# A change to a kernel

A Trainium2 kernel in raw Bass. Each change is traced through the code before it is run; then its result is given, and at the end why.

## The inputs

From the reference program:

~~~python
kernel_name = 'mk_flamingo_gated_d1_seqx_r4_5f485a'
~~~

The reference program's inputs, by name, type and shape:

~~~text
x: float32 [4, 512, 1024]
ctx_4096: float32 [4, 64, 1024]
g_xattn: float32 [1]
g_ffn: float32 [1]
L0_xattn_Wq: float32 [4096, 1024]
L0_xattn_Wk: float32 [1024, 1024]
L0_xattn_Wv: float32 [1024, 1024]
L0_xattn_Wd: float32 [1024, 4096]
L0_ffn_w_gate: float32 [512, 1024]
L0_ffn_s_wgate: float32 [512]
L0_ffn_w_up: float32 [512, 1024]
L0_ffn_s_wup: float32 [512]
L0_ffn_w_down: float32 [1024, 512]
L0_ffn_s_wdown: float32 [1024]
L0_ffn_inv_gate: float32 [1024]
L0_ffn_inv_up: float32 [1024]
L0_ffn_inv_inter: float32 [512]
~~~

## The kernel

This version passes the check below. Parts that the changes do not touch are left out, as marked.

~~~python
from contextlib import ExitStack
import numpy as np
import concourse.bass as bass
from concourse import mybir
F32 = mybir.dt.float32
F32R = mybir.dt.float32r
BF16 = mybir.dt.bfloat16
ACT = mybir.ActivationFunctionType
ALU = mybir.AluOpType
AX_X = mybir.AxisListType.X
P = 128
BATCH, SEQ, DIM = 4, 512, 1024
HEADS, KV_HEADS, HD, KEYS = 32, 8, 128, 64
FFN = 512
HALVES = 2
EC = DIM // P
FC = FFN // P
HTOK = BATCH * SEQ // HALVES
HTILES = HTOK // P
TILES = HALVES * HTILES
PTILES = SEQ // P
HKEYS = BATCH * KEYS // HALVES
PAIRS = HEADS // 2
UPP = HTILES // 2
GROUPS = KV_HEADS
UPG = 2 * UPP
UNITS = PAIRS * UPP
CH = 512
KVC = 256
KVB = 2 * DIM // KVC
SMALL = 3 * KVB + 12
GAP = 19328 - 17408 - 1024 - 18
SCALE = float(HD) ** -0.5
EPS = 1e-5
MAGIC = 12582912.0
QMAX = 127.0
LIMIT = 10.0
MASKED = -3.0e38
C_ID, C_COS, C_SIN, C_MASK, C_KCOS, C_KSIN = 0, 128, 128 + 4 * 128, 128 + 8 * 128, 192 + 8 * 128, 320 + 8 * 128
C_ATT = C_KCOS
C_ALL = C_KSIN + 128
def constants():
# ... lines 43 to 48 left out
    t[:, C_ID:C_ID + P] = np.eye(P, dtype=f)
    t[:, C_COS:C_SIN] = cos.reshape(PTILES, P, HD).transpose(1, 0, 2).reshape(P, -1)
    t[:, C_SIN:C_MASK] = sin.reshape(PTILES, P, HD).transpose(1, 0, 2).reshape(P, -1)
    t[:, C_MASK:C_KCOS] = np.where(np.arange(KEYS)[None, :] <= np.arange(P)[:, None], 0.0, MASKED)
    t[:, C_KCOS:C_KSIN] = np.tile(cos[:KEYS], (2, 1))
    t[:, C_KSIN:] = np.tile(sin[:KEYS], (2, 1))
    return t
def gated_block(nc, x, ctx_t, g_att, g_ffn, wq_t, wk_t, wv_t, wd_t, wg_t, wu_t, wo_t,
                s_gate, s_up, s_down, inv_gate, inv_up, inv_inter, consts, out):
    kv_dram = nc.dram_tensor("kv_scratch", (HALVES * GROUPS, P, 4, HKEYS), F32, kind="Internal").ap()
    x1_dram = nc.dram_tensor("x1_scratch", (TILES, P, DIM), F32, kind="Internal").ap()
    root = ExitStack()
    with root:
        def sem(name):
            return root.enter_context(nc.semaphore(name))
        def sb(stack, name, shape, dt):
            return stack.enter_context(nc.sbuf_tensor(name, [P] + shape, dt))
        cst = sb(root, "cst", [C_ATT], F32)
        eps = sb(root, "eps", [1], F32)
# ... lines 68 to 76 left out
        psum = root.enter_context(nc.psum_tensor("psum", [P, 8 * CH], F32))
        def bank(b, n=1):
            return psum[:, b * CH:(b + n) * CH]
        with ExitStack() as s:
            kcst = sb(s, "kcst", [C_ALL - C_ATT], F32)
            ctx = sb(s, "ctx", [EC, BATCH * KEYS], F32)
            ctx_hi = sb(s, "ctx_hi", [EC, BATCH * KEYS], F32R)
            ctx_lo = sb(s, "ctx_lo", [EC, BATCH * KEYS], F32R)
            kv_w = sb(s, "kv_w", [2, EC, KVC], F32)
            kv_hi = sb(s, "kv_hi", [2, EC, KVC], F32R)
            kv_lo = sb(s, "kv_lo", [2, EC, KVC], F32R)
            kv_a = sb(s, "kv_a", [KVC], F32)
            kv_b = sb(s, "kv_b", [KVC], F32)
            kv_all = sb(s, "kv_all", [2, GROUPS, 2, BATCH * KEYS], F32R)
        with ExitStack() as s:
            pt_hi = sb(s, "pt_hi", [2, 2, P], F32R)
            pt_lo = sb(s, "pt_lo", [2, 2, P], F32R)
            with ExitStack() as over:
                xp_a = sb(over, "xp_a", [2, DIM], F32)
            vw_hi = sb(s, "vw_hi", [2, 2, DIM], F32R)
            with ExitStack() as over:
                xp_b = sb(over, "xp_b", [2, DIM], F32)
            vw_lo = sb(s, "vw_lo", [2, 2, DIM], F32R)
            k_t = sb(s, "k_t", [2, HKEYS], F32R)
            v_t = sb(s, "v_t", [2, HKEYS + KEYS], F32R)
            q_hi = sb(s, "q_hi", [4, P], F32R)
            q_lo = sb(s, "q_lo", [4, P], F32R)
            prob = sb(s, "prob", [4, KEYS], F32)
            xt_hi = sb(s, "xt_hi", [EC, HTOK], F32R)
            xt_lo = sb(s, "xt_lo", [EC, HTOK], F32R)
            wq_hi = sb(s, "wq_hi", [2, EC * 256], F32R)
            wq_lo = sb(s, "wq_lo", [2, EC * 256], F32R)
            wd_hi = sb(s, "wd_hi", [4, CH], F32R)
            wd_lo = sb(s, "wd_lo", [4, CH], F32R)
            wq_st = sb(s, "wq_st", [2, CH], F32)
            wd_st = sb(s, "wd_st", [2, CH], F32)
            rot = sb(s, "rot", [2, CH], F32)
            red = sb(s, "red", [3, 4], F32)
# ... lines 115 to 143 left out
            v_su = sb(s, "v_su", [FFN], F32)
# ... lines 145 to 149 left out
        kv_ps, kv_dve, kv_tp, kv_out, kv_out_lo = sem("kv_ps"), sem("kv_dve"), sem("kv_tp"), sem("kv_out"), sem("kv_out_lo")
        kv_store = sem("kv_store")
        x_in = [sem(f"x_in{t}") for t in range(HTILES)]
        xs_in = [sem("xs_in0"), sem("xs_in1")]
        xl_in = [sem(f"xl_in{t}") for t in range(HTILES)]
        part_done, stat_done, root_done, small_done, xn_done = sem("part_done"), sem("stat_done"), sem("root_done"), sem("small_done"), sem("xn_done")
        xt_ps, xt_hi_done, xt_lo_done = sem("xt_ps"), sem("xt_hi_done"), sem("xt_lo_done")
        wq_in = [sem("wq_in0"), sem("wq_in1")]
        wd_in = [sem("wd_in0"), sem("wd_in1")]
        wq_hi_done, wq_lo_done = sem("wq_hi_done"), sem("wq_lo_done")
        wd_hi_done, wd_lo_done = sem("wd_hi_done"), sem("wd_lo_done")
        k_in, v_in = sem("k_in"), sem("v_in")
        q_done, rope_mul, rope_done, qt_ps, q_hi_done, q_lo_done = sem("q_done"), sem("rope_mul"), sem("rope_done"), sem("qt_ps"), sem("q_hi_done"), sem("q_lo_done")
        s_done, mask_done, max_done, sub_done, exp_done = sem("s_done"), sem("mask_done"), sem("max_done"), sem("sub_done"), sem("exp_done")
        sum_done, rcp_done, p_done = sem("sum_done"), sem("rcp_done"), sem("p_done")
        pt_ps, pt_hi_done, pt_lo_done = sem("pt_ps"), sem("pt_hi_done"), sem("pt_lo_done")
        vw_ps, vw_hi_done, vw_lo_done = sem("vw_ps"), sem("vw_hi_done"), sem("vw_lo_done")
        o_ps, o_done = sem("o_ps"), sem("o_done")
        x1_store = sem("x1_store")
        fw_in = [sem("fw_in0"), sem("fw_in1"), sem("fw_in2")]
        fv_in, fw_done = sem("fv_in"), sem("fw_done")
        xa_in = [sem("xa_in0"), sem("xa_in1")]
# ... lines 172 to 181 left out
        Q_BANK, T_BANK, S_BANK, O_BANK, V_BANK = 0, 2, 3, 4, 6
        scores = bank(S_BANK)[:, 0:2 * P]
# ... lines 184 to 188 left out
        def taken(tile):
            return stat_order.index(tile) + 1
        def rows_of(half, t):
            if half == 0 or t < 2 or t >= 6:
                return xn[:, t % 2, :]
            return (xp_a if t < 4 else xp_b)[:, t % 2, :]
        def w_view(t):
            return t[:, :, :].rearrange("p b (c n) -> p b c n", n=256)
        block = root.enter_context(nc.Block())
        @block.sync
        def _(sp):
            sp.dma_start(ctx[:, :, :], ctx_t).then_inc(ctx_in, 16)
            def stat_rows(t):
                if t >= 2:
                    sp.wait_ge(part_done, taken(HTILES + t - 2))
                sp.dma_start(xn[:, t % 2, :], x[HTILES + t, :, :]).then_inc(xs_in[t % 2], 16)
            for b in range(KVB):
                w, n = (wk_t, b) if b < KVB // 2 else (wv_t, b - KVB // 2)
                if b >= 2:
                    sp.wait_ge(kv_hi_done, b - 1)
                    sp.wait_ge(kv_lo_done, b - 1)
                sp.dma_start(kv_w[:, b % 2, :, :], w[:, :, n * KVC:(n + 1) * KVC]).then_inc(kv_in[b % 2], 16)
                if b == 0:
                    sp.dma_start(cst[:, :], consts[:, 0:C_ATT]).then_inc(cst_in, 16)
# ... lines 213 to 222 left out
            stat_rows(6)
            stat_rows(7)
            for k in range(2, 4):
                sp.wait_ge(wq_hi_done, k - 1)
                sp.wait_ge(wq_lo_done, k - 1)
                sp.dma_start(wq_st[:, k % 2, :], wq_t[0, :, k * CH:(k + 1) * CH]).then_inc(wq_in[k % 2], 16)
                sp.wait_ge(wd_hi_done, k - 1)
                sp.wait_ge(wd_lo_done, k - 1)
                sp.dma_start(wd_st[:, k % 2, :], wd_t[0, :, k * CH:(k + 1) * CH]).then_inc(wd_in[k % 2], 16)
            for kind in range(2):
                sp.wait_ge(kv_out, KVB * (kind + 1))
                sp.wait_ge(kv_out_lo, KVB * (kind + 1))
                for h in range(HALVES):
                    for part in range(2):
                        sp.dma_start(kv_dram[h * GROUPS:(h + 1) * GROUPS, :, 2 * kind + part, :].rearrange("g p k -> p g k"),
                                     kv_all[:, kind, :, part, h * HKEYS:(h + 1) * HKEYS].bitcast(F32)).then_inc(kv_store, 16)
            sp.wait_ge(kv_store, 16 * 8)
            def load_v(group):
                sp.dma_start(v_t[:, :, 0:HKEYS].bitcast(F32), kv_dram[group, :, 2:4, :]).then_inc(v_in, 16)
                sp.dma_start(v_t[:, :, HKEYS:].bitcast(F32), kv_dram[group, :, 2:4, 0:KEYS]).then_inc(v_in, 16)
            def load_w(st, w, hi_done, lo_done, w_in, pair, k, pair_row):
                n = 4 * pair + k
                sp.wait_ge(hi_done, n - 1)
                sp.wait_ge(lo_done, n - 1)
                sp.dma_start(st[:, k % 2, :], w[pair_row, :, k * CH:(k + 1) * CH]).then_inc(w_in[k % 2], 16)
            load_v(0)
            for half in range(HALVES):
                with sp.Fori(0, GROUPS) as g:
                    for s in range(UPG):
                        par, dt = s // UPP, s % UPP
                        pair = half * PAIRS + g * 2 + (par + 1)
                        nxt = (g * 2 + par + 1) % PAIRS
                        load_w(wq_st, wq_t, wq_hi_done, wq_lo_done, wq_in, pair, dt, nxt)
                        if dt >= 2:
                            load_w(wd_st, wd_t, wd_hi_done, wd_lo_done, wd_in, pair, 2 * dt - 4, nxt)
                            load_w(wd_st, wd_t, wd_hi_done, wd_lo_done, wd_in, pair, 2 * dt - 3, nxt)
                        if s == 0:
                            sp.wait_ge(vw_ps, g * 8 + (half * GROUPS * 8 + 2))
                            sp.dma_start(k_t[:, :, :].bitcast(F32), kv_dram[g + half * GROUPS, :, 0:2, :]).then_inc(k_in, 16)
                        if s == 6:
                            sp.wait_ge(vw_ps, g * 8 + (half * GROUPS * 8 + 8))
                            load_v((g + (half * GROUPS + 1)) % (HALVES * GROUPS))
                if half == 0:
                    for t in range(2):
                        sp.dma_start(xn[:, t, :], x[HTILES + t, :, :]).then_inc(xl_in[t], 16)
                    sp.wait_ge(o_ps, (UNITS - UPP) * 4)
                    for t in range(2, 6):
                        dst = xp_a if t < 4 else xp_b
# ... lines 271 to 274 left out
                    for t in range(HTILES):
                        sp.wait_ge(x1_store, 16 * HTILES)
                        sp.wait_ge(part_done, TILES + t + 1)
                        sp.dma_start(acc[:, t, :], x[HTILES + t, :, :]).then_inc(x_in[t], 16)
            sp.wait_ge(q_done, HALVES * UNITS)
            for w in (wq_in, wd_in):
                for k in range(2):
                    sp.wait_ge(w[k], 16 * 2 * (HALVES * PAIRS + 1))
            sp.wait_ge(wq_hi_done, 4 * (HALVES * PAIRS + 1))
            sp.wait_ge(wq_lo_done, 4 * (HALVES * PAIRS + 1))
            sp.wait_ge(wd_hi_done, 4 * (HALVES * PAIRS + 1))
            sp.wait_ge(wd_lo_done, 4 * (HALVES * PAIRS + 1))
            for n, w in enumerate((wg_t, wu_t)):
                sp.dma_start(w_st[:, n, :], w).then_inc(fw_in[n], 16)
            sp.dma_start(w_st[:, 2, :], wo_t).then_inc(fw_in[2], 16)
            sp.wait_ge(qt_ps, HALVES * UNITS)
            for dst, src in ((v_ig, inv_gate), (v_iu, inv_up), (v_sd, s_down), (v_ii, inv_inter), (v_sg, s_gate), (v_su, s_up)):
                sp.dma_start(dst[:, :], src.partition_broadcast(P)).then_inc(fv_in, 16)
            sp.wait_ge(x1_store, TILES * 16)
            sp.wait_ge(part_done, 2 * TILES)
            sp.wait_ge(v_in, 32 * (HALVES * GROUPS + 1))
            for k in range(2):
                sp.dma_start(xa[:, k, :], x1_dram[k, :, :]).then_inc(xa_in[k], 16)
            def run(i, todo, there):
                for s in todo:
                    if there(s):
                        sp.wait_ge(y_done, i * 2 + (s + 1))
                        sp.dma_start(xa[:, s % 2, :], x1_dram[(i * 2 + (s + 2)) % TILES, :, :]).then_inc(xa_in[s % 2], 16)
                    if there(s - 2):
                        if there(s - 4):
                            sp.wait_ge(sum2_done, i * 2 + (s - 3))
                        sp.dma_start(xb[:, s % 2, :], x1_dram[i * 2 + (s - 2), :, :]).then_inc(xb_in[s % 2], 16)
                    if there(s - 3):
                        sp.wait_ge(sum2_done, i * 2 + (s - 2))
                        sp.dma_start(out[i * 2 + (s - 3), :, :], res[:, (s - 3) % 2, :]).then_inc(out_store[(s - 3) % 2], 16)
# ... lines 310 to 317 left out
        def _(pe):
            def three(dst, a_hi, a_lo, b_hi, b_lo, start, stop):
                pe.matmul(dst, a_hi, b_hi, start=start, stop=False)
                pe.matmul(dst, a_hi, b_lo, start=False, stop=False)
                return pe.matmul(dst, a_lo, b_hi, start=False, stop=stop)
            pe.wait_ge(ctx_hi_done, 1)
            pe.wait_ge(ctx_lo_done, 1)
            pe.wait_ge(cst_in, 16)
            def kv_turn(m):
                pe.wait_ge(kv_dve, m + 1)
                if m >= 2:
                    pe.wait_ge(kv_out, m - 1)
                    pe.wait_ge(kv_out_lo, m - 1)
                for j in range(2):
                    ins = pe.transpose(bank(2 + m % 2)[:, j * P:(j + 1) * P], kv_a[:, j * P:(j + 1) * P], ident)
                ins.then_inc(kv_tp, 1)
            for b in range(KVB):
                pe.wait_ge(kv_hi_done, b + 1)
                pe.wait_ge(kv_lo_done, b + 1)
                for kt in range(2):
                    m = 2 * b + kt
                    for ec in range(EC):
                        cols = slice(kt * P, (kt + 1) * P)
                        ins = three(bank(m % 2)[:, 0:KVC], ctx_hi[:, ec, cols], ctx_lo[:, ec, cols],
                                    kv_hi[:, b % 2, ec, :], kv_lo[:, b % 2, ec, :], ec == 0, ec == EC - 1)
                    ins.then_inc(kv_ps, 1)
                    if m >= 1:
                        kv_turn(m - 1)
            kv_turn(2 * KVB - 1)
            for half in range(HALVES):
                for t in range(HTILES):
# ... lines 349 to 352 left out
                    for ec in range(EC):
                        ins = pe.transpose(bank(6 * (t % 2), 2)[:, ec * P:(ec + 1) * P],
                                           rows_of(half, t)[:, ec * P:(ec + 1) * P], ident)
                    ins.then_inc(xt_ps, 1)
                pe.wait_ge(xt_hi_done, half * HTILES + HTILES)
                pe.wait_ge(xt_lo_done, half * HTILES + HTILES)
                def run(base, pair0, todo, there):
                    def queries(s, part):
                        par, dt = (s // UPP) % 2, s % UPP
                        t, e0 = part // 2, 4 * (part % 2)
                        if part == 0:
# ... lines 364 to 366 left out
                            if there(s - 2):
                                pe.wait_ge(rope_mul, base + (s - 1))
                        cols = slice((2 * dt + t) * P, (2 * dt + t + 1) * P)
                        dst = bank(Q_BANK + s % 2)[:, t * 256:(t + 1) * 256]
# ... lines 371 to 373 left out
                        if part == 3:
                            ins.then_inc(q_done, 1)
                    def turn_queries(n):
                        pe.wait_ge(rope_done, base + (n + 1))
                        for j in range(4):
                            ins = pe.transpose(bank(T_BANK)[:, j * P:(j + 1) * P], rot[:, 0, j * P:(j + 1) * P], ident)
                        ins.then_inc(qt_ps, 1)
                    def score(n):
                        bl = (n % UPP) // 2
                        if n % UPG == 0:
                            pe.wait_ge(k_in, (base + n) * 2 + 16)
                        pe.wait_ge(q_hi_done, base + (n + 1))
                        pe.wait_ge(q_lo_done, base + (n + 1))
                        for t in range(2):
                            for hd in range(2):
                                at = hd if bl == 0 else 1 - hd
                                keys = slice(bl * KEYS, (bl + 1) * KEYS)
                                ins = three(scores[:, t * P + at * KEYS:t * P + (at + 1) * KEYS], q_hi[:, 2 * t + hd, :],
                                            q_lo[:, 2 * t + hd, :], k_t[:, 0, keys], k_t[:, 1, keys], True, True)
                        ins.then_inc(s_done, 1)
                    def turn_probs(n):
                        pe.wait_ge(p_done, base + (n + 1))
                        for t in range(2):
                            ins = pe.transpose(p_turned[:, t * P:(t + 1) * P],
                                               prob[:, 2 * t:2 * t + 2, :].rearrange("p a b -> p (a b)"), ident)
                        ins.then_inc(pt_ps, 1)
                    def outputs(n, c):
                        par, bl, t, nn = (n // UPP) % 2, (n % UPP) // 2, c // 2, c % 2
                        if c == 0:
                            pe.wait_ge(pt_hi_done, base + (n + 1))
                            pe.wait_ge(pt_lo_done, base + (n + 1))
                            if n % UPP == 0:
                                pe.wait_ge(vw_hi_done, (pair0 + n // UPP) * 8 + 8)
                                pe.wait_ge(vw_lo_done, (pair0 + n // UPP) * 8 + 8)
                        if there(n - 1) or c >= 2:
                            pe.wait_ge(o_done, (base + n) * 4 + (c - 1))
                        cols = slice(nn * CH, (nn + 1) * CH)
                        three(bank(O_BANK + c % 2), pt_hi[:, n % 2, t, :], pt_lo[:, n % 2, t, :],
                              vw_hi[:, par, bl, cols], vw_lo[:, par, bl, cols], True, True).then_inc(o_ps, 1)
                    def values(s, hd):
                        par, n = (s // UPP) % 2, s % UPP
                        k = 2 * n + hd
                        if s % UPG == 0 and hd == 0:
                            pe.wait_ge(v_in, (base + s) * 4 + 32)
                        pe.wait_ge(wd_hi_done, (pair0 + s // UPP) * 4 + (k + 1))
                        pe.wait_ge(wd_lo_done, (pair0 + s // UPP) * 4 + (k + 1))
# ... lines 420 to 423 left out
                        three(bank(V_BANK + hd), v_t[:, 0, keys], v_t[:, 1, keys], wd_hi[:, k, :],
                              wd_lo[:, k, :], True, True).then_inc(vw_ps, 1)
                    for s in todo:
                        q, v = there(s), there(s) and s % UPP < 2
# ... lines 428 to 457 left out
            def ffn(i, todo, there):
                for s in todo:
# ... lines 460 to 467 left out
                    if there(s - 1):
# ... lines 469 to 474 left out
                        for ec in range(EC):
                            ins = pe.matmul(bank(5), qu[:, 1 - k, ec, :], wu[:, ec, :], start=(ec == 0), stop=(ec == EC - 1))
                        ins.then_inc(gu_ps, 1)
                    if there(s - 2):
                        pe.wait_ge(ci_done, i * 2 + (s - 1))
                        if there(s - 3):
                            pe.wait_ge(r_done, i * 2 + (s - 2))
                        for c in range(FC):
                            ins = pe.transpose(bank(6)[:, c * P:(c + 1) * P], xi[:, k, c * P:(c + 1) * P], ident)
                        ins.then_inc(ti_ps, 1)
                    if there(s):
                        pe.wait_ge(cg_done, i * 2 + (s + 1))
                        for ec in range(EC):
                            ins = pe.transpose(bank(0, 2)[:, ec * P:(ec + 1) * P], xg[:, k, ec * P:(ec + 1) * P], ident)
                        ins.then_inc(tg_ps, 1)
                        pe.wait_ge(cu_done, i * 2 + (s + 1))
                        for ec in range(EC):
                            ins = pe.transpose(bank(2, 2)[:, ec * P:(ec + 1) * P], xu[:, k, ec * P:(ec + 1) * P], ident)
                        ins.then_inc(tu_ps, 1)
            pe.wait_ge(fw_done, 3)
            ffn(0, range(4), lambda n: n >= 0)
            with pe.Fori(2, TILES // 2) as i:
                ffn(i, range(2), lambda n: True)
            ffn(0, range(TILES, TILES + 3), lambda n: n < TILES)
        @block.scalar
        def _(act):
            act.wait_ge(gate_in, 32)
            act.activation(gates[:, :], gates[:, :], ACT.Tanh).then_inc(gate_done, 1)
            act.wait_ge(ctx_in, 16)
            act.activation(ctx_hi[:, :, :], ctx[:, :, :], ACT.Copy).then_inc(ctx_hi_done, 1)
            def kv_copy(m):
                b, kt = m // 2, m % 2
                g0 = 2 * (b % (KVB // 2))
                act.wait_ge(kv_tp, m + 1)
                act.activation(kv_all[:, b // (KVB // 2), g0:g0 + 2, 0, kt * P:(kt + 1) * P],
                               bank(2 + m % 2)[:, 0:KVC].rearrange("p (g k) -> p g k", g=2), ACT.Copy).then_inc(kv_out, 1)
            def split_wq(slot, k, count):
                act.wait_ge(wq_in[k % 2], count * 16)
                act.activation(wq_hi[:, slot, k * CH:(k + 1) * CH], wq_st[:, k % 2, :], ACT.Copy).then_inc(wq_hi_done, 1)
            def split_wd(k, count):
                act.wait_ge(wd_in[k % 2], count * 16)
                act.activation(wd_hi[:, k, :], wd_st[:, k % 2, :], ACT.Copy).then_inc(wd_hi_done, 1)
            for b in range(KVB):
                act.wait_ge(kv_in[b % 2], 16 * (b // 2 + 1))
                if b >= 2:
                    act.wait_ge(kv_ps, 2 * (b - 1))
                act.activation(kv_hi[:, b % 2, :, :], kv_w[:, b % 2, :, :], ACT.Copy).then_inc(kv_hi_done, 1)
                if b >= 2:
                    kv_copy(2 * (b - 2))
                    kv_copy(2 * (b - 2) + 1)
            for m in range(2 * KVB - 4, 2 * KVB):
                kv_copy(m)
            for k in range(4):
                split_wq(0, k, k // 2 + 1)
                split_wd(k, k // 2 + 1)
            act.wait_ge(eps_set, 1)
            def root(n):
                act.wait_ge(stat_done, TILES * n)
                act.activation(newton[:, 0, :], mv[:, :, 1], ACT.Sqrt, bias=eps[:, 0:1]).then_inc(root_done, 1)
            root(1)
            act.wait_ge(kv_store, 16 * 8)
            for half in range(HALVES):
                for t in range(HTILES):
                    act.wait_ge(xt_ps, half * HTILES + t + 1)
                    act.activation(xt_hi[:, :, t * P:(t + 1) * P],
                                   bank(6 * (t % 2), 2).rearrange("p (c n) -> p c n", c=EC), ACT.Copy).then_inc(xt_hi_done, 1)
                def run(base, pair0, todo, there):
                    def copy_values(s, hd):
                        par, n = (s // UPP) % 2, s % UPP
                        if n == 0 and hd == 0 and there(s - UPG):
                            act.wait_ge(o_ps, (base + (s - UPP)) * 4)
                        act.wait_ge(vw_ps, (pair0 + s // UPP) * 4 + (2 * n + hd + 1))
                        cols = slice(n * CH, (n + 1) * CH)
                        for bl in range(2):
                            rows = slice(64 * ((hd + bl) % 2), 64 * ((hd + bl) % 2) + 64)
                            act.activation(vw_hi[rows, par, bl, cols], bank(V_BANK + hd)[rows, :], ACT.Copy).then_inc(vw_hi_done, 1)
                    for s in todo:
                        par, dt = (s // UPP) % 2, s % UPP
# ... lines 553 to 555 left out
                        if there(s):
                            if dt == 0 and there(s - UPP):
                                act.wait_ge(q_done, base + s)
                            split_wq(1 - par, dt, nxt * 2 + (dt // 2 + 1))
                        if there(s) and dt >= 2:
                            for k in (2 * dt - 4, 2 * dt - 3):
                                act.wait_ge(vw_ps, (pair0 + s // UPP) * 4 + (k + 1))
                                split_wd(k, nxt * 2 + (k // 2 + 1))
                        if there(s - 2):
                            act.wait_ge(pt_ps, base + (s - 1))
                            act.activation(pt_hi[:, s % 2, :, :], p_turned.rearrange("p (t n) -> p t n", t=2), ACT.Copy).then_inc(pt_hi_done, 1)
                        if there(s - 1):
                            act.wait_ge(qt_ps, base + s)
                            act.activation(q_hi[:, :, :], bank(T_BANK).rearrange("p (j n) -> p j n", j=4), ACT.Copy).then_inc(q_hi_done, 1)
                        if there(s - 1):
                            act.wait_ge(sub_done, base + s)
                            act.activation(prob[:, :, :], prob[:, :, :], ACT.Exp, scale=SCALE).then_inc(exp_done, 1)
                        if there(s) and dt < 2:
                            copy_values(s, 1)
                run(half * UNITS, half * PAIRS, range(UPG), lambda n: n >= 0)
                with act.Fori(1, GROUPS) as g:
                    run(g * UPG + half * UNITS, g * 2 + half * PAIRS, range(UPG), lambda n: True)
                run(half * UNITS, half * PAIRS, range(UNITS, UNITS + 3), lambda n: n < UNITS)
# ... lines 579 to 582 left out
            act.wait_ge(fw_in[0], 16)
            act.activation(wg[:, :, :].rearrange("p c n -> p (c n)"), w_st[:, 0, :], ACT.Copy).then_inc(fw_done, 1)
            act.wait_ge(small_done, SMALL)
            def ffn(i, todo, there):
                for s in todo:
# ... lines 588 to 596 left out
                    if there(s) and s == 1 and not there(-1):
                        act.wait_ge(fw_in[2], 16)
                        act.activation(wo[:, :, :].rearrange("p c n -> p (c n)"), w_st[:, 2, :], ACT.Copy).then_inc(fw_done, 1)
                    if there(s - 3):
                        act.wait_ge(ti_ps, i * 2 + (s - 2))
                        act.activation(qi[:, (s - 3) % 2, :, :].rearrange("p c n -> p (c n)"), bank(6), ACT.Copy, bias=-MAGIC).then_inc(qi_done, 1)
                    if there(s - 1):
                        act.wait_ge(tg_ps, i * 2 + s)
# ... lines 605 to 623 left out
            def lower(dst, full, hi, done):
                pool.tensor_tensor(dst, full, hi.bitcast(F32), ALU.subtract).then_inc(done, 1)
            pool.wait_ge(ctx_hi_done, 1)
            lower(ctx_lo[:, :, :], ctx[:, :, :], ctx_hi[:, :, :], ctx_lo_done)
            def split_wq(slot, k, done):
                pool.wait_ge(wq_hi_done, done)
                cols = slice(k * CH, (k + 1) * CH)
                lower(wq_lo[:, slot, cols], wq_st[:, k % 2, :], wq_hi[:, slot, cols], wq_lo_done)
            def split_wd(k, done):
                pool.wait_ge(wd_hi_done, done)
                lower(wd_lo[:, k, :], wd_st[:, k % 2, :], wd_hi[:, k, :], wd_lo_done)
# ... lines 635 to 638 left out
                def run(base, pair0, todo, there):
                    for s in todo:
                        par, dt = (s // UPP) % 2, s % UPP
                        if there(s - 1):
                            pool.wait_ge(rope_mul, base + s)
                            pool.tensor_tensor(rot[:, 0, :], rot[:, 0, :], rot[:, 1, :], ALU.add).then_inc(rope_done, 1)
                        if there(s):
                            split_wq(1 - par, dt, (pair0 + (s // UPP + 1)) * 4 + (dt + 1))
                        if there(s) and dt >= 2:
                            for k in (2 * dt - 4, 2 * dt - 3):
                                split_wd(k, (pair0 + (s // UPP + 1)) * 4 + (k + 1))
# ... lines 650 to 678 left out
        def _(dve):
            dve.memset(eps[:, 0:1], EPS).then_inc(eps_set, 1)
            def lower(dst, full, hi, done):
                dve.tensor_tensor(dst, full, hi.bitcast(F32), ALU.subtract).then_inc(done, 1)
            dve.wait_ge(kcst_in, 16)
# ... lines 684 to 686 left out
            def kv_rows(m):
                nonlocal chain
                dve.wait_ge(kv_ps, m + 1)
                if m >= 1:
                    dve.wait_ge(kv_tp, m)
                if m >= KVB:
                    dve.tensor_copy(kv_a[:, :], bank(m % 2)[:, 0:KVC]).then_inc(kv_dve, 1)
                    return
                src, a, b = (v.rearrange("p (g d) -> p g d", g=2) for v in (bank(m % 2)[:, 0:KVC], kv_a[:, :], kv_b[:, :]))
                dve.tensor_tensor(a, src, kcos, ALU.mult).then_inc(small_done, 1)
                for d, e in ((slice(0, 64), slice(64, 128)), (slice(64, 128), slice(0, 64))):
                    dve.tensor_tensor(b[:, :, d], src[:, :, e], ksin[:, :, d], ALU.mult).then_inc(small_done, 1)
                chain += 3
                dve.wait_ge(small_done, chain)
                dve.tensor_tensor(kv_a[:, :], kv_a[:, :], kv_b[:, :], ALU.add).then_inc(kv_dve, 1)
            def kv_low(m):
                b, kt = m // 2, m % 2
                g0, cols = 2 * (b % (KVB // 2)), slice(kt * P, (kt + 1) * P)
                dve.wait_ge(kv_out, m + 1)
                kind = b // (KVB // 2)
                lower(kv_all[:, kind, g0:g0 + 2, 1, cols], bank(2 + m % 2)[:, 0:KVC].rearrange("p (g k) -> p g k", g=2),
                      kv_all[:, kind, g0:g0 + 2, 0, cols], kv_out_lo)
            def statistics(parts, src):
                for n in range(2):
                    ins = dve.bn_stats(stat[:, 2 * parts + n, :], src[:, n * CH:(n + 1) * CH])
                ins.then_inc(part_done, 1)
            def aggregate(t):
                dve.bn_aggr(mv[:, t, :], stat[:, 2 * t:2 * t + 2, :]).then_inc(stat_done, 1)
            def reciprocal_root(n, done, at):
                dve.wait_ge(root_done, n)
                dve.reciprocal(newton[:, 1, :], newton[:, 0, :]).then_inc(small_done, 1)
                dve.wait_ge(small_done, at + 1)
                dve.tensor_tensor(newton[:, 2, :], newton[:, 1, :], newton[:, 1, :], ALU.mult).then_inc(small_done, 1)
                dve.wait_ge(small_done, at + 2)
                dve.scalar_tensor_tensor(out=newton[:, 2, :], in0=mv[:, :, 1], scalar=eps[:, 0:1], in1=newton[:, 2, :],
                                         op0=ALU.add, op1=ALU.mult).then_inc(small_done, 1)
                dve.wait_ge(small_done, at + 3)
                dve.tensor_scalar(newton[:, 2, :], newton[:, 2, :], -0.5, 1.5, ALU.mult, ALU.add).then_inc(small_done, 1)
                dve.wait_ge(small_done, at + 4)
                dve.tensor_tensor(done, newton[:, 1, :], newton[:, 2, :], ALU.mult).then_inc(small_done, 1)
            def row_statistics(tile):
                if tile < HTILES:
                    dve.wait_ge(x_in[tile], 16)
                    statistics(tile, acc[:, tile, :])
                else:
                    dve.wait_ge(xs_in[tile % 2], 16 * ((tile - HTILES) // 2 + 1))
                    statistics(tile, xn[:, tile % 2, :])
            for b in range(KVB + 1):
                if b < KVB:
                    dve.wait_ge(kv_hi_done, b + 1)
                    if b >= 2:
                        dve.wait_ge(kv_ps, 2 * (b - 1))
                    lower(kv_lo[:, b % 2, :, :], kv_w[:, b % 2, :, :], kv_hi[:, b % 2, :, :], kv_lo_done)
                for m in (2 * b - 2, 2 * b - 1):
                    if m >= 0:
                        kv_rows(m)
                    if m >= 2:
                        kv_low(m - 2)
                if b >= 1:
                    row_statistics(b - 1)
                if b >= 3:
                    row_statistics(HTILES + b - 3)
            kv_low(2 * KVB - 2)
            kv_low(2 * KVB - 1)
            row_statistics(TILES - 2)
            row_statistics(TILES - 1)
# ... lines 753 to 757 left out
            reciprocal_root(1, rstd1[:, :], 3 * KVB + 1)
            dve.wait_ge(small_done, 3 * KVB + 6)
            for half in range(HALVES):
                def normalise(t):
                    tile = half * HTILES + t
                    if half == 0:
                        if t >= 2:
                            dve.wait_ge(xt_ps, t - 1)
                        src = acc[:, t, :]
                    else:
                        dve.wait_ge(xl_in[t], 16)
                        src = rows_of(half, t)
                    dve.tensor_scalar(rows_of(half, t), src, mean1[:, tile:tile + 1], rstd1[:, tile:tile + 1],
                                      ALU.subtract, ALU.mult).then_inc(xn_done, 1)
# ... lines 772 to 782 left out
                def run(base, pair0, todo, there):
# ... lines 784 to 798 left out
                    def softmax_a(n):
                        dve.wait_ge(s_done, base + (n + 1))
                        if n % 2 == 0:
                            view = scores[:, 0:P].rearrange("p (h k) -> p h k", h=2)
                            dve.tensor_tensor(view, view, cst[:, C_MASK:C_MASK + KEYS].unsqueeze(1).broadcast_to([P, 2, KEYS]),
                                              ALU.add).then_inc(mask_done, 1)
                            dve.wait_ge(mask_done, pair0 * 2 + (n // 2 + 1))
                        view = scores.rearrange("p (s k) -> p s k", s=4)
                        dve.tensor_reduce(red[:, 0, :], view, AX_X, ALU.max).then_inc(max_done, 1)
                        dve.wait_ge(max_done, base + (n + 1))
                        dve.tensor_tensor(prob[:, :, :], view, red[:, 0, :].unsqueeze(2).broadcast_to([P, 4, KEYS]),
                                          ALU.subtract).then_inc(sub_done, 1)
                    def softmax_b(n):
                        dve.wait_ge(exp_done, base + (n + 1))
                        dve.tensor_reduce(red[:, 1, :], prob[:, :, :], AX_X, ALU.add).then_inc(sum_done, 1)
                        dve.wait_ge(sum_done, base + (n + 1))
                        dve.reciprocal(red[:, 2, :], red[:, 1, :]).then_inc(rcp_done, 1)
                        dve.wait_ge(rcp_done, base + (n + 1))
                        dve.scalar_tensor_tensor(out=prob[:, :, :], in0=prob[:, :, :], scalar=gates[:, 0:1],
                                                 in1=red[:, 2, :].unsqueeze(2).broadcast_to([P, 4, KEYS]),
                                                 op0=ALU.mult, op1=ALU.mult).then_inc(p_done, 1)
                    def add(n, c):
                        tile, cols = 2 * (n % UPP) + c // 2, slice((c % 2) * CH, (c % 2 + 1) * CH)
                        dve.wait_ge(o_ps, (base + n) * 4 + (c + 1))
                        src = bank(O_BANK + c % 2)
                        if n < UPP and first and c % 2 == 0:
                            dve.wait_ge(x_in[tile], 16 * (half + 1))
                        dve.tensor_tensor(acc[:, tile, cols], src, acc[:, tile, cols], ALU.add).then_inc(o_done, 1)
                    def low_values(s, hd):
                        par, n = (s // UPP) % 2, s % UPP
                        cols = slice(n * CH, (n + 1) * CH)
                        for bl in range(2):
                            rows = slice(64 * ((hd + bl) % 2), 64 * ((hd + bl) % 2) + 64)
                            dve.wait_ge(vw_hi_done, (pair0 + s // UPP) * 8 + (4 * n + 2 * hd + bl + 1))
                            lower(vw_lo[rows, par, bl, cols], bank(V_BANK + hd)[rows, :], vw_hi[rows, par, bl, cols], vw_lo_done)
                    first = not there(-1)
                    for s in todo:
                        v = there(s) and s % UPP < 2
                        if there(s - 1):
                            rope(s - 1)
                        if there(s - 2):
                            softmax_b(s - 2)
                        if there(s - 3):
                            add(s - 3, 1)
                            add(s - 3, 2)
                        if there(s - 2):
                            dve.wait_ge(pt_hi_done, base + (s - 1))
                            lower(pt_lo[:, s % 2, :, :], p_turned.rearrange("p (t n) -> p t n", t=2), pt_hi[:, s % 2, :, :], pt_lo_done)
                        if there(s - 1):
                            dve.wait_ge(q_hi_done, base + s)
                            lower(q_lo[:, :, :], bank(T_BANK).rearrange("p (j n) -> p j n", j=4), q_hi[:, :, :], q_lo_done)
                        if there(s - 3):
                            add(s - 3, 3)
                        if v:
                            low_values(s, 0)
                        if there(s - 1):
                            softmax_a(s - 1)
                        if there(s - 2):
                            add(s - 2, 0)
                        if v:
# ... lines 859 to 862 left out
                run(half * UNITS, half * PAIRS, range(UNITS, UNITS + 3), lambda n: n < UNITS)
            dve.wait_ge(o_done, HALVES * UNITS * 4)
            for t in range(HTILES):
                statistics(HTILES + t, acc[:, t, :])
# ... lines 867 to 871 left out
            reciprocal_root(2, rstd2[:, :], at)
            dve.wait_ge(small_done, at + 5)
            dve.scalar_tensor_tensor(out=shift2[:, :], in0=mv[:, :, 0], scalar=-1.0, in1=rstd2[:, :],
                                     op0=ALU.mult, op1=ALU.mult).then_inc(small_done, 1)
# ... lines 876 to 935 left out
def kernel(x, ctx_4096, g_xattn, g_ffn, L0_xattn_Wq, L0_xattn_Wk, L0_xattn_Wv, L0_xattn_Wd, L0_ffn_w_gate, L0_ffn_s_wgate,
# ... lines 937 to 939 left out
    def rows(w, n):
        return np.ascontiguousarray(np.asarray(w).T.reshape(n, P, -1).transpose(1, 0, 2))
# ... lines 942 to 955 left out
    aps = [nc.dram_tensor(f"in_{n}", v.shape, mybir.dt.from_np(v.dtype), kind="ExternalInput").ap() for n, v in a.items()]
    out = nc.dram_tensor("out_x", (TILES, P, DIM), F32, kind="ExternalOutput").ap()
# ... lines 958 to 961 left out
~~~

## The check

Each version is built for the chip and then run in the instruction-level simulator with its race detector on. The run must end, and the outputs must be finite and agree with the reference within bounds. A version can fail by a data race, a semaphore race, a deadlock, NaN or inf, wrong values, a read of memory that it has not written, or a refusal by the build. The simulator fills memory that was never written with NaN and refuses most reads of bytes that still belong to an earlier tile.

## Change 1, to the kernel above

~~~diff
--- before.py
+++ after.py
@@ -29,7 +29,7 @@
 KVC = 256
 KVB = 2 * DIM // KVC
 SMALL = 3 * KVB + 12
-GAP = 19328 - 17408 - 1024 - 18
+GAP = 18688 - 17408 - 1024 - 18
 SCALE = float(HD) ** -0.5
 EPS = 1e-5
 MAGIC = 12582912.0
@@ -55,7 +55,7 @@
     return t
 def gated_block(nc, x, ctx_t, g_att, g_ffn, wq_t, wk_t, wv_t, wd_t, wg_t, wu_t, wo_t,
                 s_gate, s_up, s_down, inv_gate, inv_up, inv_inter, consts, out):
-    kv_dram = nc.dram_tensor("kv_scratch", (HALVES * GROUPS, P, 4, HKEYS), F32, kind="Internal").ap()
+    kv_dram = nc.dram_tensor("kv_scratch", (HALVES * GROUPS, P, 3, HKEYS), F32, kind="Internal").ap()
     x1_dram = nc.dram_tensor("x1_scratch", (TILES, P, DIM), F32, kind="Internal").ap()
     root = ExitStack()
     with root:
@@ -87,7 +87,8 @@
             kv_lo = sb(s, "kv_lo", [2, EC, KVC], F32R)
             kv_a = sb(s, "kv_a", [KVC], F32)
             kv_b = sb(s, "kv_b", [KVC], F32)
-            kv_all = sb(s, "kv_all", [2, GROUPS, 2, BATCH * KEYS], F32R)
+            k_all = sb(s, "k_all", [GROUPS, BATCH * KEYS], F32)
+            v_all = sb(s, "v_all", [2, GROUPS, BATCH * KEYS], F32R)
         with ExitStack() as s:
             pt_hi = sb(s, "pt_hi", [2, 2, P], F32R)
             pt_lo = sb(s, "pt_lo", [2, 2, P], F32R)
@@ -97,10 +98,9 @@
             with ExitStack() as over:
                 xp_b = sb(over, "xp_b", [2, DIM], F32)
             vw_lo = sb(s, "vw_lo", [2, 2, DIM], F32R)
-            k_t = sb(s, "k_t", [2, HKEYS], F32R)
+            k_t = sb(s, "k_t", [HKEYS], F32)
             v_t = sb(s, "v_t", [2, HKEYS + KEYS], F32R)
-            q_hi = sb(s, "q_hi", [4, P], F32R)
-            q_lo = sb(s, "q_lo", [4, P], F32R)
+            q_t = sb(s, "q_t", [4, P], F32)
             prob = sb(s, "prob", [4, KEYS], F32)
             xt_hi = sb(s, "xt_hi", [EC, HTOK], F32R)
             xt_lo = sb(s, "xt_lo", [EC, HTOK], F32R)
@@ -159,7 +159,7 @@
         wq_hi_done, wq_lo_done = sem("wq_hi_done"), sem("wq_lo_done")
         wd_hi_done, wd_lo_done = sem("wd_hi_done"), sem("wd_lo_done")
         k_in, v_in = sem("k_in"), sem("v_in")
-        q_done, rope_mul, rope_done, qt_ps, q_hi_done, q_lo_done = sem("q_done"), sem("rope_mul"), sem("rope_done"), sem("qt_ps"), sem("q_hi_done"), sem("q_lo_done")
+        q_done, rope_mul, rope_done, qt_ps, qt_done = sem("q_done"), sem("rope_mul"), sem("rope_done"), sem("qt_ps"), sem("qt_done")
         s_done, mask_done, max_done, sub_done, exp_done = sem("s_done"), sem("mask_done"), sem("max_done"), sem("sub_done"), sem("exp_done")
         sum_done, rcp_done, p_done = sem("sum_done"), sem("rcp_done"), sem("p_done")
         pt_ps, pt_hi_done, pt_lo_done = sem("pt_ps"), sem("pt_hi_done"), sem("pt_lo_done")
@@ -229,17 +229,20 @@
                 sp.wait_ge(wd_hi_done, k - 1)
                 sp.wait_ge(wd_lo_done, k - 1)
                 sp.dma_start(wd_st[:, k % 2, :], wd_t[0, :, k * CH:(k + 1) * CH]).then_inc(wd_in[k % 2], 16)
-            for kind in range(2):
-                sp.wait_ge(kv_out, KVB * (kind + 1))
-                sp.wait_ge(kv_out_lo, KVB * (kind + 1))
+            def store(part, src):
                 for h in range(HALVES):
-                    for part in range(2):
-                        sp.dma_start(kv_dram[h * GROUPS:(h + 1) * GROUPS, :, 2 * kind + part, :].rearrange("g p k -> p g k"),
-                                     kv_all[:, kind, :, part, h * HKEYS:(h + 1) * HKEYS].bitcast(F32)).then_inc(kv_store, 16)
-            sp.wait_ge(kv_store, 16 * 8)
+                    sp.dma_start(kv_dram[h * GROUPS:(h + 1) * GROUPS, :, part, :].rearrange("g p k -> p g k"),
+                                 src[:, :, h * HKEYS:(h + 1) * HKEYS]).then_inc(kv_store, 16)
+            sp.wait_ge(kv_out, KVB)
+            store(0, k_all[:, :, :])
+            sp.wait_ge(kv_out, 2 * KVB)
+            store(1, v_all[:, 0, :, :].bitcast(F32))
+            sp.wait_ge(kv_out_lo, KVB)
+            store(2, v_all[:, 1, :, :].bitcast(F32))
+            sp.wait_ge(kv_store, 16 * 6)
             def load_v(group):
-                sp.dma_start(v_t[:, :, 0:HKEYS].bitcast(F32), kv_dram[group, :, 2:4, :]).then_inc(v_in, 16)
-                sp.dma_start(v_t[:, :, HKEYS:].bitcast(F32), kv_dram[group, :, 2:4, 0:KEYS]).then_inc(v_in, 16)
+                sp.dma_start(v_t[:, :, 0:HKEYS].bitcast(F32), kv_dram[group, :, 1:3, :]).then_inc(v_in, 16)
+                sp.dma_start(v_t[:, :, HKEYS:].bitcast(F32), kv_dram[group, :, 1:3, 0:KEYS]).then_inc(v_in, 16)
             def load_w(st, w, hi_done, lo_done, w_in, pair, k, pair_row):
                 n = 4 * pair + k
                 sp.wait_ge(hi_done, n - 1)
@@ -258,7 +261,7 @@
                             load_w(wd_st, wd_t, wd_hi_done, wd_lo_done, wd_in, pair, 2 * dt - 3, nxt)
                         if s == 0:
                             sp.wait_ge(vw_ps, g * 8 + (half * GROUPS * 8 + 2))
-                            sp.dma_start(k_t[:, :, :].bitcast(F32), kv_dram[g + half * GROUPS, :, 0:2, :]).then_inc(k_in, 16)
+                            sp.dma_start(k_t[:, :], kv_dram[g + half * GROUPS, :, 0, :]).then_inc(k_in, 16)
                         if s == 6:
                             sp.wait_ge(vw_ps, g * 8 + (half * GROUPS * 8 + 8))
                             load_v((g + (half * GROUPS + 1)) % (HALVES * GROUPS))
@@ -327,7 +330,8 @@
                 pe.wait_ge(kv_dve, m + 1)
                 if m >= 2:
                     pe.wait_ge(kv_out, m - 1)
-                    pe.wait_ge(kv_out_lo, m - 1)
+                    if m - 2 >= KVB:
+                        pe.wait_ge(kv_out_lo, m - 1 - KVB)
                 for j in range(2):
                     ins = pe.transpose(bank(2 + m % 2)[:, j * P:(j + 1) * P], kv_a[:, j * P:(j + 1) * P], ident)
                 ins.then_inc(kv_tp, 1)
@@ -382,14 +386,13 @@
                         bl = (n % UPP) // 2
                         if n % UPG == 0:
                             pe.wait_ge(k_in, (base + n) * 2 + 16)
-                        pe.wait_ge(q_hi_done, base + (n + 1))
-                        pe.wait_ge(q_lo_done, base + (n + 1))
+                        pe.wait_ge(qt_done, base + (n + 1))
                         for t in range(2):
                             for hd in range(2):
                                 at = hd if bl == 0 else 1 - hd
                                 keys = slice(bl * KEYS, (bl + 1) * KEYS)
-                                ins = three(scores[:, t * P + at * KEYS:t * P + (at + 1) * KEYS], q_hi[:, 2 * t + hd, :],
-                                            q_lo[:, 2 * t + hd, :], k_t[:, 0, keys], k_t[:, 1, keys], True, True)
+                                ins = pe.matmul(scores[:, t * P + at * KEYS:t * P + (at + 1) * KEYS], q_t[:, 2 * t + hd, :],
+                                                k_t[:, keys], start=True, stop=True)
                         ins.then_inc(s_done, 1)
                     def turn_probs(n):
                         pe.wait_ge(p_done, base + (n + 1))
@@ -504,9 +507,9 @@
             act.activation(ctx_hi[:, :, :], ctx[:, :, :], ACT.Copy).then_inc(ctx_hi_done, 1)
             def kv_copy(m):
                 b, kt = m // 2, m % 2
-                g0 = 2 * (b % (KVB // 2))
+                g0, cols = 2 * (b % (KVB // 2)), slice(kt * P, (kt + 1) * P)
                 act.wait_ge(kv_tp, m + 1)
-                act.activation(kv_all[:, b // (KVB // 2), g0:g0 + 2, 0, kt * P:(kt + 1) * P],
+                act.activation(k_all[:, g0:g0 + 2, cols] if m < KVB else v_all[:, 0, g0:g0 + 2, cols],
                                bank(2 + m % 2)[:, 0:KVC].rearrange("p (g k) -> p g k", g=2), ACT.Copy).then_inc(kv_out, 1)
             def split_wq(slot, k, count):
                 act.wait_ge(wq_in[k % 2], count * 16)
@@ -532,7 +535,7 @@
                 act.wait_ge(stat_done, TILES * n)
                 act.activation(newton[:, 0, :], mv[:, :, 1], ACT.Sqrt, bias=eps[:, 0:1]).then_inc(root_done, 1)
             root(1)
-            act.wait_ge(kv_store, 16 * 8)
+            act.wait_ge(kv_store, 16 * 6)
             for half in range(HALVES):
                 for t in range(HTILES):
                     act.wait_ge(xt_ps, half * HTILES + t + 1)
@@ -566,7 +569,7 @@
                             act.activation(pt_hi[:, s % 2, :, :], p_turned.rearrange("p (t n) -> p t n", t=2), ACT.Copy).then_inc(pt_hi_done, 1)
                         if there(s - 1):
                             act.wait_ge(qt_ps, base + s)
-                            act.activation(q_hi[:, :, :], bank(T_BANK).rearrange("p (j n) -> p j n", j=4), ACT.Copy).then_inc(q_hi_done, 1)
+                            act.activation(q_t[:, :, :], bank(T_BANK).rearrange("p (j n) -> p j n", j=4), ACT.Copy).then_inc(qt_done, 1)
                         if there(s - 1):
                             act.wait_ge(sub_done, base + s)
                             act.activation(prob[:, :, :], prob[:, :, :], ACT.Exp, scale=SCALE).then_inc(exp_done, 1)
@@ -703,9 +706,8 @@
                 b, kt = m // 2, m % 2
                 g0, cols = 2 * (b % (KVB // 2)), slice(kt * P, (kt + 1) * P)
                 dve.wait_ge(kv_out, m + 1)
-                kind = b // (KVB // 2)
-                lower(kv_all[:, kind, g0:g0 + 2, 1, cols], bank(2 + m % 2)[:, 0:KVC].rearrange("p (g k) -> p g k", g=2),
-                      kv_all[:, kind, g0:g0 + 2, 0, cols], kv_out_lo)
+                lower(v_all[:, 1, g0:g0 + 2, cols], bank(2 + m % 2)[:, 0:KVC].rearrange("p (g k) -> p g k", g=2),
+                      v_all[:, 0, g0:g0 + 2, cols], kv_out_lo)
             def statistics(parts, src):
                 for n in range(2):
                     ins = dve.bn_stats(stat[:, 2 * parts + n, :], src[:, n * CH:(n + 1) * CH])
@@ -740,7 +742,7 @@
                 for m in (2 * b - 2, 2 * b - 1):
                     if m >= 0:
                         kv_rows(m)
-                    if m >= 2:
+                    if m - 2 >= KVB:
                         kv_low(m - 2)
                 if b >= 1:
                     row_statistics(b - 1)
@@ -844,9 +846,6 @@
                         if there(s - 2):
                             dve.wait_ge(pt_hi_done, base + (s - 1))
                             lower(pt_lo[:, s % 2, :, :], p_turned.rearrange("p (t n) -> p t n", t=2), pt_hi[:, s % 2, :, :], pt_lo_done)
-                        if there(s - 1):
-                            dve.wait_ge(q_hi_done, base + s)
-                            lower(q_lo[:, :, :], bank(T_BANK).rearrange("p (j n) -> p j n", j=4), q_hi[:, :, :], q_lo_done)
                         if there(s - 3):
                             add(s - 3, 3)
                         if v:
~~~

### Trace

1. Hunks in order.
- `GAP`: 19328 becomes 18688, a filler in the last-phase layout.
- `kv_dram`: the third dim goes from 4 to 3.
- `kv_all` becomes `k_all` [8,256] F32 and `v_all` [2,8,256] F32R.
- `k_t` becomes [128] F32. `q_hi`/`q_lo` become `q_t` [4,128] F32.
- `q_hi_done`/`q_lo_done` become `qt_done`.
- SP: `store(part, src)`, six stores, `kv_store` 96, and `load_v` slices 1:3.
- SP: `k_t` is loaded from slice 0.
- PE: `kv_turn` waits on `kv_out_lo` only for m-2 >= 8.
- PE: `score` is one fp32 matmul per block, waiting on `qt_done`.
- ACT: `kv_copy` writes `k_all` or `v_all`, `kv_store` is waited at 96, and one copy goes to `q_t`.
- DVE: `kv_low` runs only for V turns. The `q_lo` subtraction and its `q_hi_done` wait are removed.

2. Does `GAP` match? Old attention stack in words: pt 1024, vw_hi to 5120, vw_lo to 9216, k_t to 9472, v_t (384) to 9856, q_hi/q_lo to 10880, prob to 11136, xt_hi to 19328. New: k_t to 9344, v_t to 9728, q_t to 10240, prob to 10496, xt_hi to 18688. The constant is the xt_lo start in both. The filler is 238, positive, and everything behind it shifts by the same 640 as xt_lo, wq and wd. The lead part ends at 18450. The printed xa load waits for `x1_store`, `part_done` and `v_in`, so the attention buffers under it are dead. Many of the remaining last-phase lines are left out.

3. Does the first phase overlap early writes? kcst 256, ctx three times 2048 to 6400, kv_w/kv_hi/kv_lo to 18688, kv_a/kv_b to 19200, k_all to 21248, v_all to 25344. wq_hi, written by ACT before the stores finish, starts at 18688+8192 = 26880. That is above 25344. xt_hi and what depends on it wait for `act.wait_ge(kv_store, 16 * 6)`, and `load_v(0)` waits for the same 96. No overlap.

4. Do the K/V counts hold? KVB = 8, turns m = 0..15. `kv_out` 8 covers m = 0..7, all of K (b//4 = 0), then `store(0, ...)` runs. `kv_out` 16 covers the V high part. `kv_low` runs when m-2 >= 8: m = 10..15 gives turns 8..13, and the tail gives 14 and 15, eight increments, matching `wait_ge(kv_out_lo, KVB)`. PE at m = 10 waits for 10-1-8 = 1, the increment of turn 8, the last reader of bank 2. At m = 9 only `kv_out` 8 matters, since turn 7 has no subtraction. At m = 15 the wait is 6, turn 13. Six DMAs give 96. Correct.

5. Are the DRAM slices written before reading? Slice 0 is K, 1 V high, 2 V low. `load_v` reads 1:3, and `k_t` reads slice 0 with shape [P,128] on both sides. All stores precede by `kv_store` 96. `k_in` still gains 16 per group: `(base + n) * 2 + 16` gives 16 at n = 0 and 32 at n = 8.

6. Are the score operands legal and right? `q_t` and `k_t` are both F32, and the output is 64 fp32 columns of one bank, `start=True, stop=True`. Each block is its own group, so a cleared bit harms no partial sum. Full fp32 instead of a three-term split does not lose accuracy. `q_t` is written by the ACT copy and `score` waits `qt_done, base + (n + 1)`, one increment per unit.

7. What went with the removed DVE block? First the rotation buffer: may `rope(s)` overwrite `rot` while PE transposes it? DVE reaches `rope(s)` after `softmax_a(s - 1)`, which waits `s_done`. That comes from `score(s-1)`, which waited `qt_done`, set by a copy that waited `qt_ps`. Closed by `dve.wait_ge(s_done, base + (n + 1))`.

8. May `score(s-1)` overwrite scores still read by `softmax_a(s-2)`? Formerly `q_lo_done` from DVE ordered this. Now ACT, before the q_t copy of step s, passes `act.wait_ge(pt_ps, base + (s - 1))`. That comes from `turn_probs(s-2)`, which waited `p_done` s-1, which DVE raises after `softmax_a(s-2)`. For s = 2: `pt_ps` 1, `p_done` 1. The score columns are safe.

9. What of the other columns of that bank? The constants are `Q_BANK, T_BANK, S_BANK, O_BANK, V_BANK = 0, 2, 3, 4, 6`: Q uses 0 and 1 and T all 512 columns of 2, O uses 4 and 5, V uses 6 and 7. `scores` takes 0:256 of bank 3. The definition of `p_turned` is left out, yet 256 columns of bank 3 are the only ones these uses leave free, so it very probably shares bank 3 with `scores`.

10. Who reads `p_turned` in step s? ACT copies `pt_hi`, before its q copy. DVE does `lower(pt_lo[...], p_turned..., pt_hi[...], pt_lo_done)` after `pt_hi_done` s-1. Formerly DVE ran the `q_lo` subtraction right after it, and PE's `wait_ge(q_lo_done, base + (n + 1))` thereby placed `score(s-1)` after this read. Now, apart from the `k_in` wait at a group's first unit, `score(s-1)` waits only for ACT's `qt_done` = s, which depends on `pt_ps` and `qt_ps`, neither of which follows DVE's read. At s = 2, ACT can finish pt_hi(0) and q_t(1), PE can start score(1) in bank 3, and DVE, released by `pt_hi_done` 1, is reading bank 3 on all partitions. The Trainium skill's PSUM page states that a TensorE write and a VectorE read in one bank and quadrant collide even at disjoint columns.

11. Does another PE wait cover it? Only `outputs(s-2, 0)` waits `pt_lo_done` s-1. `outputs(s-3, 3)` waits `o_done` at 4(s-3)+2, i.e. `add(s-3, 1)`, which DVE issues before the subtraction, so it does not help. The PE order inside `run` is left out. DVE consumes `softmax_a(s - 1)` and then `add(s - 2, 0)`, which matches score first and `outputs(s-2, 0)` after, but this is not proof. If outputs came first, its `pt_lo_done` wait would close the hazard.

12. T_BANK reuse: DVE no longer reads it. ACT's read is covered by `qt_done` if `score(n-1)` precedes `turn_queries(n)`, and the step layout suggests that.

13. Weighing: layout, counts, slices and operands close. The one open edge is DVE's read of `p_turned` against PE's score write in bank 3, an edge that only the removed `q_lo_done` visibly supplied. It depends on two unseen facts, both pointed to by printed lines. The forecast is a PSUM bank conflict reported as a race in the first units of attention. If `outputs(s-2, 0)` is issued ahead of the score, the version passes.

Verdict before the run: it fails with a data race (chance of passing: 42 in 100).

### Result

The version passed the check.

## Why change 1 passed

A near version failed with a data race:

~~~text
RaceCondition: Single-core race (core 0)
WRITE(v_su) without proper synchronization with prior op WRITE(red) which is DVE instruction #2130, but this WRITE is only synchronized with DVE instructions through #2126. The current op is SDMA packets on HWDGE queue of SP (qSPDynamicHW) engines 0,1,2,3,4,5,6,7,8,9,10,11,12,13,14,15 (#373 on engine 0).
Prior Instruction I-7460 : DVE TensorReduce wait:S[s_done]>=128 out=[dt.float32@red_set:[[12, 128], [1, 4]]] in=[dt.float32@psum_set+1536:[[4096, 128], [64, 4], [1, 64]]] op=AluOpType.max axis=AxisListType.X  update:S[max_done]++1
[cut]
~~~

From that version to this one:

~~~diff
--- before.py
+++ after.py
@@ -30,5 +30,5 @@
 KVB = 2 * DIM // KVC
 SMALL = 3 * KVB + 12
-GAP = 19328 - 17408 - 1024 - 18
+GAP = 18688 - 17408 - 1024 - 18
 SCALE = float(HD) ** -0.5
 EPS = 1e-5
~~~

The easiest thing to break was the last-phase address map. Dropping `q_lo` (512 words) and the low half of `k_t` (128) moves `xt_lo`, `rot`, `red` and what lies between down by 640 words. `GAP = 18688 - 17408 - 1024 - 18` lowers the filler by the same 640, from 878 to 238.

The near version kept 19328. Its message names `WRITE(v_su)` against `WRITE(red)`, the `softmax_a` reduction waiting `s_done` >= 128. Before loading the vectors SP waits `sp.wait_ge(qt_ps, HALVES * UNITS)`, 128. That covers the last reads of `rot`, but the last score and its reduction come later.

By the printed sizes `rot` is at 41216 to 42240 and `red` at 42240 to 42252. An overlap puts the misplaced 512-word `v_su` at a start between 41728 and 42252. Lowered by 640 it ends before 42124, clear of `red`. The rule, from message and code: a buffer laid over another must be ordered behind the last access to the bytes it overlaps, and here the `qt_ps` wait covers `rot`, not `red`. The older kernel was protected because its stack really started `xt_lo` at 19328.

The trace in hindsight. Step 13 went wrong, and step 10 gave its interleaving without the PE order that it needs. "an edge that only the removed `q_lo_done` visibly supplied" was ranked first although it rested on two unprinted facts: the place of `p_turned` and PE's order in `run`. Printed code already offers an edge: `outputs` with `c == 0` waits `pt_lo_done, base + (n + 1)`, which orders the score behind DVE's read if issued before it. Step 11 named it and step 13 still forecast the conflict. The run reports none; whether order, bank placement or the reach of the simulator's check explains that is not shown, and for the chip that stays open.

Step 2 computed 19328 and 18688 correctly, but closed the overlay on the `xa` load's waits. It never visited the `v_ig` to `v_su` loads, issued earlier behind `qt_ps`. Summing on to `rot` and `red` would have shown that this wait holds only while these vectors stay clear of `red`, so the constant was the deciding line. The counts in steps 3, 4, 5 and 8 recount correctly.

To carry over. When buffers are removed from a stack that a later phase overlays by a hand-set filler, recompute the filler, then check each early overlaying DMA's wait against the last access of the exact bytes beneath it.
